# A change to a kernel

A Trainium2 kernel in raw Bass. Each change is traced through the code before it is run; then its result is given, and at the end why.

## The inputs

From the reference program:

~~~python
kernel_name = 'mk_cond_seq_d2_seqx_r2_886ad0'
~~~

The reference program's inputs, by name, type and shape:

~~~text
x: float32 [8, 512, 512]
cond_2048: float32 [8, 1024]
mask_BxS_ik0: int32 [8, 512]
mask_BxSx1_fk1: float32 [8, 512, 1]
L0_cond_norm_scale: float32 [512]
L0_cond_norm_bias: float32 [512]
L0_cond_Wq: float32 [512, 512]
L0_cond_bq: float32 [512]
L0_cond_Wk: float32 [512, 512]
L0_cond_bk: float32 [512]
L0_cond_Wv: float32 [512, 512]
L0_cond_bv: float32 [512]
L0_cond_film_emb_W: float32 [1024, 1024]
L0_cond_film_emb_b: float32 [1024]
L0_cond_film_norm_scale: float32 [512]
L0_cond_film_norm_bias: float32 [512]
L0_cond_film_out_W: float32 [512, 512]
L0_cond_film_out_b: float32 [512]
L1_cond_ln_w: float32 [512]
L1_cond_ln_b: float32 [512]
L1_cond_Wq: float32 [512, 512]
L1_cond_bq: float32 [512]
L1_cond_Wk: float32 [512, 512]
L1_cond_bk: float32 [512]
L1_cond_Wv: float32 [512, 512]
L1_cond_bv: float32 [512]
L1_cond_W_emb: float32 [1024, 1024]
L1_cond_b_emb: float32 [1024]
L1_cond_ln2_w: float32 [512]
L1_cond_ln2_b: float32 [512]
L1_cond_W_out: float32 [512, 512]
L1_cond_b_out: float32 [512]
~~~

## The kernel

This version passes the check below. Parts that the changes do not touch are left out, as marked.

~~~python
from contextlib import ExitStack
import concourse.bass as bass
from concourse import mybir
F32 = mybir.dt.float32
F32R = mybir.dt.float32r
I32 = mybir.dt.int32
ALU = mybir.AluOpType
ACT = mybir.ActivationFunctionType
AX_X = mybir.AxisListType.X
P = 128
BATCHES, SEQ, DIM, EMB = 8, 512, 512, 1024
TILES = SEQ // P
CHUNKS = DIM // P
EMB_CHUNKS = EMB // P
LAYERS = 2
HEADS = (16, 8)
ITERS = LAYERS * BATCHES
EPS = 1e-5
MASKED_0 = -1e30
MASKED_1 = -1e6
Q, K, V, O = range(4)
SPLIT_ORDER = (K, V, Q, O)
FILM_PARTS = 4
RAW_PARTS = ([("weights", 0, m) for m in (K, V, Q)] + [("film", 0, n) for n in range(FILM_PARTS)]
             + [("weights", 0, O)] + [("film", 1, n) for n in range(FILM_PARTS)]
             + [("weights", 1, m) for m in SPLIT_ORDER])
RAW_BEFORE_0, RAW_IN_0, RAW_IN_LAST_0 = 3, 10, 15
FILM_AT = (O, K)
VCOLS = P + 2
BCOLS = P + 4
GROUP = 256
PARAMS = (5 + 2) * CHUNKS
LN_SCALE, LN_BIAS, BK, FILM_SCALE, FILM_BIAS, FILM_EMB_BIAS = (r * CHUNKS for r in range(6))
def build_program(nc, a, out):
    with ExitStack() as ctx:
        def sb(name, shape, dt=F32):
            return ctx.enter_context(nc.sbuf_tensor(name, shape, dt))
        def sem(name):
            return ctx.enter_context(nc.semaphore(name))
        x_mid = nc.dram_tensor("x_between_layers", [BATCHES, SEQ, DIM], F32).ap()
        def rows(ap, b):
            return ap[b, :, :].rearrange("(p t) d -> p t d", t=TILES) if isinstance(b, int) else \
                ap[bass.ds(b, 1), :, :].rearrange("a (p t) d -> (a p) t d", t=TILES)
# ... lines 44 to 47 left out
        raw = sb("raw_weights", [P, 2 * CHUNKS, DIM])
        bias_q = sb("bias_q", [P, DIM])
        bias_v = sb("bias_v", [P, CHUNKS, P])
        bias_o = sb("bias_o", [P, DIM])
        param_in = sb("param_in", [PARAMS, LAYERS, P])
        params = sb("params", [P, LAYERS, PARAMS])
        ident = sb("ident", [P, P])
        ones = sb("ones", [P, P], F32R)
        head_blocks = [sb(f"head_blocks_{n}", [P, P]) for n in range(LAYERS)]
        minus_half = sb("minus_half", [P, TILES])
        table_scratch = sb("table_scratch", [P, 2])
        mask_top = sb("mask_top", [P, BATCHES])
        masked_in = sb("masked_in", [P, BATCHES, TILES], I32)
# ... lines 61 to 65 left out
        x_in = sb("x_in", [P, TILES, DIM])
        x_res = sb("x_res", [P, TILES, DIM])
        x_stats = sb("x_stats", [P, TILES, 6])
        x_moments = sb("x_moments", [P, TILES, 2])
        x_var = sb("x_var", [P, TILES])
        x_rstd = sb("x_rstd", [P, TILES])
        xT = sb("xT", [P, 2, SEQ])
        xT_high = sb("xT_high", [P, CHUNKS, SEQ], F32R)
        xT_low = sb("xT_low", [P, CHUNKS, SEQ], F32R)
        k_max = sb("k_max", [P, DIM])
        k_top = sb("k_top", [P, 3, CHUNKS])
        k_shift = sb("k_shift", [P, CHUNKS, P], F32R)
        k_shift_rows = sb("k_shift_rows", [P, DIM])
# ... lines 79 to 99 left out
        psum_t = ctx.enter_context(nc.psum_tensor("psum_t", [P, 2, CHUNKS, P], F32))
        psum_w = ctx.enter_context(nc.psum_tensor("psum_w", [P, 2, DIM], F32))
        psum_k = ctx.enter_context(nc.psum_tensor("psum_k", [P, TILES, DIM], F32))
# ... lines 103 to 106 left out
        film_psum = psum_t[:, 1, :, :].rearrange("p a (c b) -> p (a c) b", b=2 * BATCHES)[:, 0:2 * CHUNKS, :]
        condition_psum = psum_w[:, 1, P:P + EMB_CHUNKS * BATCHES].rearrange("p (c b) -> p c b", b=BATCHES)
        def y_psum_of(t):
            at = CHUNKS * (t % 2)
            return quads[:, at:at + CHUNKS, :]
        params_loaded = [sem("params_loaded_0"), sem("params_loaded_1")]
        params_turned, params_ready = sem("params_turned"), sem("params_ready")
        masks_loaded, consts_step, masks_step = sem("masks_loaded"), sem("consts_step"), sem("masks_step")
        emb_loaded, emb_silu, emb_turned, emb_parts_ready = (
            sem("emb_loaded"), sem("emb_silu"), sem("emb_turned"), sem("emb_parts_ready"))
        film_high_ready, film_low_ready, film_used, film_copied, film_turned, film_step = (
            sem("film_high_ready"), sem("film_low_ready"), sem("film_used"), sem("film_copied"),
            sem("film_turned"), sem("film_step"))
        raw_loaded = [sem("raw_loaded_0"), sem("raw_loaded_1")]
        mask_rows_loaded, mask_top_step = [sem("mask_rows_loaded_0"), sem("mask_rows_loaded_1")], sem("mask_top_step")
        bias_q_loaded, bias_v_loaded, bias_v_ready, bias_o_loaded = (
            sem("bias_q_loaded"), sem("bias_v_loaded"), sem("bias_v_ready"), sem("bias_o_loaded"))
        w_high_ready, w_low_ready = sem("w_high_ready"), sem("w_low_ready")
        x_tile_loaded = [sem(f"x_tile_loaded_{t}") for t in range(TILES)]
        x_loaded, x_stats_done, x_moments_done, x_scale_done, xn_ready = (
            sem("x_loaded"), sem("x_stats_done"), sem("x_moments_done"), sem("x_scale_done"), sem("xn_ready"))
        xT_psum, xT_ready, xT_high_ready, xT_low_ready = (
            sem("xT_psum"), sem("xT_ready"), sem("xT_high_ready"), sem("xT_low_ready"))
        k_psum, k_max_done, k_max_turned, k_top_step, k_shift_ready = (
            sem("k_psum"), sem("k_max_done"), sem("k_max_turned"), sem("k_top_step"), sem("k_shift_ready"))
        k_shift_spread, k_shift_rows_ready, k_shifted, k_exp_ready = (
            sem("k_shift_spread"), sem("k_shift_rows_ready"), sem("k_shifted"), sem("k_exp_ready"))
        v_psum, v_ready, v_masks_ready = sem("v_psum"), sem("v_ready"), sem("v_masks_ready")
# ... lines 135 to 138 left out
        qT_psum, qT_ready = sem("qT_psum"), sem("qT_ready")
# ... lines 140 to 148 left out
        minus_half_ready, head_blocks_ready = sem("minus_half_ready"), sem("head_blocks_ready")
        waits_passed = sem("waits_passed")
        MASK_STEPS = 6
        HEAD_BLOCK_PIECES = sum(2 + 2 * (h // CHUNKS) for h in HEADS)
        ATT_STEPS = 3 + CHUNKS
        FILM_STEPS = 6
        block = ctx.enter_context(nc.Block())
        def film_slot(layer, part):
            n = RAW_PARTS.index(("film", layer, part))
            return raw[:, n % 2 * CHUNKS:(n % 2 + 1) * CHUNKS, :], raw_loaded[n % 2], 16 * (n // 2 + 1)
        mask_rows = [m[:, :, :] for m in (y, x_res)]
        def wait_apart(eng, semaphore, value):
            eng.wait_ge(semaphore, value)
            eng.sem_inc(waits_passed, 1)
        def run_iterations(eng, iteration, output_stage):
            for layer in range(LAYERS):
                first, last = layer * BATCHES, layer * BATCHES + BATCHES - 1
                iteration(layer, first, first > 0, True)
                with eng.Fori(first + 1, last) as i:
                    iteration(layer, i, True, True)
                iteration(layer, last, True, last + 1 < ITERS)
            output_stage(LAYERS - 1, ITERS - 1)
        def fixed(i, value):
            return isinstance(i, int) and i == value
        def residual_of(j):
            return x_in if fixed(j, ITERS - 1) else x_res
        def gated_of(j):
            return (xT_high, xT_low) if fixed(j, ITERS - 1) else (gT_high, gT_low)
        LAST_0, FIRST_1 = BATCHES - 1, BATCHES
        @block.sync
        def _(sp):
            def key(layer, name):
                return a[("L0_cond_", "L1_cond_")[layer] + name]
            def load_raw(n):
                kind, layer, part = RAW_PARTS[n]
                if n >= 2:
                    kind_before = RAW_PARTS[n - 2][0]
                    used = sum(p[0] == kind_before for p in RAW_PARTS[:n - 1])
                    if kind_before == "film":
                        sp.wait_ge(film_low_ready, CHUNKS * used)
                    else:
                        sp.wait_ge(w_low_ready, CHUNKS * used)
                slot = raw[:, n % 2 * CHUNKS:(n % 2 + 1) * CHUNKS, :]
                if kind == "film":
                    weights = key(layer, ("film_emb_W", "W_emb")[layer])[
                        part % 2 * EMB // 2:(part % 2 + 1) * EMB // 2, part // 2 * DIM:(part // 2 + 1) * DIM]
                else:
                    weights = key(layer, NAMES[layer][part])
                sp.dma_start(slot, weights.rearrange("(c p) n -> p c n", p=P)).then_inc(raw_loaded[n % 2], 16)
            def load_x(i, layer):
                if layer:
                    sp.wait_ge(stored, 16 * (i - BATCHES + 1))
                sp.dma_start(x_in[:, :, :], rows(source[layer], i - BATCHES * layer)).then_inc(x_loaded, 16)
            def load_bias(layer, m, to, loaded):
                sp.dma_start(to, key(layer, BIAS_NAMES[layer][m]).partition_broadcast(P)).then_inc(loaded, 16)
            def load_params(layer):
                at = 0
                for name in PARAM_NAMES[layer]:
                    n = a[name].shape[0] // P
                    sp.dma_start(param_in[at:at + n, layer, :], a[name].rearrange("(c p) -> c p", p=P))\
                      .then_inc(params_loaded[layer], 16)
                    at += n
            bias_v_row = bias_v[:, :, :].rearrange("p g n -> p (g n)")
            for t in range(TILES):
                sp.dma_start(x_in[:, t, :], rows(source[0], 0)[:, t, :]).then_inc(x_tile_loaded[t], 16)
            load_raw(0)
            load_params(0)
            sp.dma_start(emb, a["cond_2048"]).then_inc(emb_loaded, 16)
            load_params(1)
            sp.dma_start(masked_in[:, :, :], a["mask_BxS_ik0"].rearrange("b (p t) -> p b t", t=TILES))\
              .then_inc(masks_loaded, 16)
            sp.dma_start(v_mask[:, BATCHES:ITERS, :],
                         a["mask_BxSx1_fk1"].rearrange("b (p t) o -> p b (t o)", t=TILES)).then_inc(masks_loaded, 16)
            load_raw(1)
            load_bias(0, Q, bias_q[:, :], bias_q_loaded)
# ... lines 224 to 227 left out
            for n in range(2):
                sp.dma_start(mask_rows[n], a["mask_BxSx1_fk1"][n * half:(n + 1) * half, :, 0].partition_broadcast(P))\
                  .then_inc(mask_rows_loaded[n], 16)
            def iteration(layer, i, with_output, with_next):
                if fixed(i, FIRST_1):
                    load_raw(RAW_IN_LAST_0)
                if with_next:
                    sp.wait_ge(xT_psum, CHUNKS * (i + 1))
                    load_x(i + 1, 1 if fixed(i, LAST_0) else layer)
                else:
                    sp.wait_ge(xT_psum, CHUNKS * ITERS)
                    sp.dma_start(x_in[:, :, :], rows(source[layer], i - BATCHES * layer)).then_inc(last_res_loaded, 16)
                if fixed(i, 0):
                    for n in range(RAW_BEFORE_0, RAW_IN_0):
                        load_raw(n)
                if with_output:
                    sp.wait_ge(mask_top_step, 2)
                    load_residual(0 if fixed(i, FIRST_1) else layer, i - 1)
                if fixed(i, LAST_0):
                    for n in range(RAW_IN_0, RAW_IN_LAST_0):
                        load_raw(n)
                    sp.wait_ge(q_biased, TILES * BATCHES)
                    load_bias(1, Q, bias_q[:, :], bias_q_loaded)
                    sp.wait_ge(att_built, BATCHES)
                    load_bias(1, V, bias_v_row, bias_v_loaded)
                if with_output:
                    store(0 if fixed(i, FIRST_1) else layer, i - 1)
                if fixed(i, FIRST_1):
                    sp.wait_ge(res_biased, TILES * BATCHES)
                    load_bias(1, O, bias_o[:, :], bias_o_loaded)
            def load_residual(layer, j):
                sp.dma_start(x_res[:, :, :], rows(source[layer], j - BATCHES * layer)).then_inc(res_loaded, 16)
            def store(layer, j):
                sp.wait_ge(o_added, TILES * (j + 1))
                sp.dma_start(rows(target[layer], j - BATCHES * layer), x_res[:, :, :]).then_inc(stored, 16)
                wait_apart(sp, stored, 16 * (j + 1))
            def output_stage(layer, j):
                for t in range(TILES):
                    sp.wait_ge(o_added, TILES * j + t + 1)
                    sp.dma_start(rows(target[layer], j - BATCHES * layer)[:, t, :], residual_of(j)[:, t, :])\
                      .then_inc(last_stored, 16)
            run_iterations(sp, iteration, output_stage)
            sp.wait_ge(stored, 16 * (ITERS - 1))
            sp.wait_ge(last_stored, 16 * TILES)
        @block.tensor
        def _(pe):
# ... lines 274 to 284 left out
            def project(tiles, m, done, before=None):
                split_products(tiles, xT_high, xT_low, m, done, before)
            def weights_split(layer, n):
                pe.wait_ge(w_high_ready, CHUNKS * (4 * layer + n + 1))
                pe.wait_ge(w_low_ready, CHUNKS * (4 * layer + n + 1))
            def film_part(layer, part):
                if part == 0:
                    if layer:
                        pe.wait_ge(gate_ready, CHUNKS * LAST_0)
                    else:
                        pe.wait_ge(xT_ready, CHUNKS)
                    pe.wait_ge(emb_parts_ready, 2)
                if part == 2:
                    pe.wait_ge(film_copied, 2 * layer + 1)
                for c in range(CHUNKS):
                    pe.wait_ge(film_low_ready, CHUNKS * (FILM_PARTS * layer + part) + c + 1)
                    for weights in (w_high, w_low):
                        first, last = part % 2 == c == 0 and weights is w_high, part % 2 and c == CHUNKS - 1
                        mm = pe.matmul(film_rows_psum, emb_parts[:, part % 2 * CHUNKS + c, :],
                                       weights[FILM_AT[layer]][:, c, :], start=first,
                                       stop=bool(last and weights is w_low))
                    mm.then_inc(film_used, 1)
            def turn_film(layer):
                pe.wait_ge(film_copied, 2 * layer + 2)
                for c in range(2 * CHUNKS):
                    mm = pe.transpose(film_psum[:, c, :], film_rows[:, c * P:(c + 1) * P],
                                      ident[0:2 * BATCHES, 0:2 * BATCHES])
                mm.then_inc(film_turned, 1)
            def turn_x(i, c):
                if c == 0:
                    pe.wait_ge(xn_ready, TILES * (i + 1))
                if c >= 2:
                    pe.wait_ge(xT_ready, CHUNKS * i + c - 1)
                elif not fixed(i, 0):
                    pe.wait_ge(qT_ready, TILES * (i - 1) + c + 3)
                for t in range(TILES):
                    mm = pe.transpose(psum_t[:, c % 2, t, :], x_in[:, t, c * P:(c + 1) * P], ident[:, :])
                mm.then_inc(xT_psum, 1)
            def turn_y(j, c):
                if c == 0:
                    pe.wait_ge(yn_ready, TILES * (j + 1))
                if c < 2:
                    pe.wait_ge(xT_ready, CHUNKS * (min(j + 2, ITERS) if isinstance(j, int) else j + 2) - 1 + c)
                else:
                    pe.wait_ge(gate_ready, CHUNKS * j + c - 1)
                for t in range(TILES):
                    mm = pe.transpose(psum_t[:, c % 2, t, :], y[:, t, c * P:(c + 1) * P], ident[:, :])
                mm.then_inc(yT_psum, 1)
            def out_projection(layer, j, *tiles):
                def gate_split(c):
                    pe.wait_ge(g_low_ready, CHUNKS * j + c + 1)
                if 0 in tiles:
                    weights_split(layer, 3)
                if tiles[-1] >= 2 or fixed(j, ITERS - 1):
                    pe.wait_ge(o_added, TILES * j + tiles[-1] - 1)
                else:
                    pe.wait_ge(q_biased, TILES * (j + 1) + tiles[-1] + 3)
                split_products([(t, psum_w[:, t % 2, :]) for t in tiles], *gated_of(j), O, o_psum,
                               gate_split if 0 in tiles else None)
            def output_stage(layer, j):
                turn_y(j, 2)
                turn_y(j, 3)
                out_projection(layer, j, 0, 1)
                out_projection(layer, j, 2)
                out_projection(layer, j, 3)
            def turn_params(layer):
                pe.wait_ge(params_loaded[layer], 16 * len(PARAM_NAMES[layer]))
                pe.transpose(psum_w[:, layer, 0:PARAMS], param_in[:, layer, :], ident[0:PARAMS, 0:PARAMS])\
                  .then_inc(params_turned, 1)
            def turn_condition():
                pe.wait_ge(emb_silu, 1)
                for c in range(EMB_CHUNKS):
                    mm = pe.transpose(condition_psum[:, c, :],
                                      emb[:, c * P:(c + 1) * P], ident[0:BATCHES, 0:BATCHES])
                mm.then_inc(emb_turned, 1)
            pe.wait_ge(consts_step, 3)
            turn_params(0)
            for c in range(CHUNKS):
                turn_x(0, c)
            def iteration(layer, i, with_output, with_next):
                with_film, layer_film = fixed(i, 0) or fixed(i, LAST_0), int(fixed(i, LAST_0))
                def k_ready(c):
                    if fixed(i, 0):
                        pe.wait_ge(w_low_ready, c + 1)
                    pe.wait_ge(xT_low_ready, CHUNKS * i + c + 1)
                if fixed(i, FIRST_1):
                    weights_split(1, 0)
# ... lines 372 to 434 left out
                def turn_att():
                    pe.wait_ge(att_built, i + 1)
                    for g in range(CHUNKS):
                        mm = pe.transpose(att_turned_psum[:, g, :], att_of[layer][:, g, 0:P], ident[:, :])
                    mm.then_inc(att_turned, 1)
                def turn_q(t):
                    pe.wait_ge(q_exp_ready, TILES * i + t + 1)
                    if t == 0:
                        pe.wait_ge(k_shift_rows_ready, i + 1)
                    elif t == 1:
                        if with_film:
                            pe.wait_ge(film_step, FILM_STEPS * layer_film + 1)
                        elif with_output:
                            pe.wait_ge(gate_ready, CHUNKS * i)
                        else:
                            pe.wait_ge(xT_ready, CHUNKS * i + 4)
                    else:
                        pe.wait_ge(qT_ready, TILES * i + t - 1)
                    for c in range(CHUNKS):
                        mm = pe.transpose(psum_t[:, t % 2, c, :], q[:, t, c * P:(c + 1) * P], ident[:, :])
                    mm.then_inc(qT_psum, 1)
                def attend(t):
                    pe.wait_ge(qT_ready, TILES * i + t + 1)
                    if t == 0:
                        pe.wait_ge(att_ready, i + 1)
                    if t >= 2:
                        pe.wait_ge(y_ready, TILES * i + t - 1)
                    for g in range(CHUNKS):
                        mm = pe.matmul(y_psum_of(t)[:, g, 0:BCOLS], qT[:, t, g, :], att_of[layer][:, g, :],
                                       start=True, stop=True)
                    mm.then_inc(y_psum, 1)
                out_layer = 0 if fixed(i, FIRST_1) else layer
                if with_output:
# ... lines 468 to 476 left out
                turn_q(0)
                turn_q(1)
                if with_output and with_next:
                    out_projection(out_layer, i - 1, 2)
                turn_q(2)
                turn_q(3)
                if with_next and not with_output:
                    turn_x(i + 1, 0)
                    turn_x(i + 1, 1)
                attend(0)
                attend(1)
                if with_next:
                    if with_output:
                        turn_x(i + 1, 0)
                        turn_x(i + 1, 1)
                        out_projection(out_layer, i - 1, 3)
                    turn_x(i + 1, 2)
                attend(2)
                if with_next:
                    turn_x(i + 1, 3)
                attend(3)
                if not with_next:
                    out_projection(out_layer, i - 1, 1)
                    out_projection(out_layer, i - 1, 2)
                    turn_y(i, 0)
                    turn_y(i, 1)
# ... lines 503 to 505 left out
        def _(dve):
            m0, m1 = slice(0, BATCHES), slice(BATCHES, ITERS)
            def next_x(i):
                if not fixed(i, 0):
                    dve.wait_ge(x_loaded, 16 * i)
                for t in range(TILES):
                    if fixed(i, 0):
                        dve.wait_ge(x_tile_loaded[t], 16)
                    dve.bn_stats(x_stats[:, t, :], x_in[:, t, :]).then_inc(x_stats_done, 1)
                for t in range(TILES):
                    wait_apart(dve, x_stats_done, TILES * i + t + 1)
                    dve.bn_aggr(x_moments[:, t, :], x_stats[:, t, :]).then_inc(x_moments_done, 1)
            def next_xn(i):
                dve.wait_ge(x_scale_done, 2 * (i + 1))
                dve.wait_ge(x_moments_done, TILES * (i + 1))
                for t in range(TILES):
                    dve.tensor_scalar(x_in[:, t, :], x_in[:, t, :], x_moments[:, t, 0:1], x_rstd[:, t:t + 1],
                                      ALU.subtract, ALU.mult).then_inc(xn_ready, 1)
            def split_weight(layer, n, c):
                m = SPLIT_ORDER[n]
                slot = RAW_PARTS.index(("weights", layer, m)) % 2
                dve.wait_ge(w_high_ready, CHUNKS * (4 * layer + n) + c + 1)
                dve.tensor_tensor(w_low[m][:, c, :], raw[:, slot * CHUNKS + c, :], w_high[m][:, c, :], ALU.subtract)\
                   .then_inc(w_low_ready, 1)
            def split_weights(layer, n):
                for c in range(CHUNKS):
                    split_weight(layer, n, c)
            def split_first_x(c):
                dve.wait_ge(xT_high_ready, c + 1)
                dve.tensor_tensor(xT_low[:, c, :], xT[:, c % 2, :], xT_high[:, c, :], ALU.subtract)\
                   .then_inc(xT_low_ready, 1)
            def v_bias_blocks(layer):
                dve.wait_ge(bias_v_loaded, 16 * (layer + 1))
                dve.wait_ge(head_blocks_ready, HEAD_BLOCK_PIECES)
                dve.tensor_tensor(bias_v[:, :, :], bias_v[:, :, :],
                                  head_blocks[layer][:, :].unsqueeze(1).to_broadcast([P, CHUNKS, P]), ALU.mult)\
                   .then_inc(bias_v_ready, 1)
            def copy_params(layer):
                dve.wait_ge(params_turned, layer + 1)
                dve.tensor_copy(params[:, layer, :], psum_w[:, layer, 0:PARAMS]).then_inc(params_ready, 1)
            def greatest_masks(n):
                half = BATCHES // 2
                dve.wait_ge(mask_rows_loaded[n], 16)
                dve.tensor_reduce(mask_top[:, n * half:(n + 1) * half], mask_rows[n], AX_X, ALU.max)\
                   .then_inc(mask_top_step, 1)
# ... lines 551 to 581 left out
            def split_film(layer, part):
                slot = film_slot(layer, part)[0]
                high, low = w_high[FILM_AT[layer]], w_low[FILM_AT[layer]]
                for c in range(CHUNKS):
                    dve.wait_ge(film_high_ready, CHUNKS * (FILM_PARTS * layer + part) + c + 1)
                    dve.tensor_tensor(low[:, c, :], slot[:, c, :], high[:, c, :], ALU.subtract)\
                       .then_inc(film_low_ready, 1)
            def copy_film_rows(layer, half):
                dve.wait_ge(film_used, CHUNKS * (FILM_PARTS * layer + 2 * half + 2))
                dve.tensor_copy(film_rows[:, half * DIM:(half + 1) * DIM], film_rows_psum).then_inc(film_copied, 1)
# ... lines 592 to 595 left out
                def param(r):
                    return params[:, layer, r:r + CHUNKS].unsqueeze(2).to_broadcast([P, CHUNKS, BATCHES])
# ... lines 598 to 618 left out
            def split_gate(j, c):
                dve.wait_ge(g_high_ready, CHUNKS * j + c + 1)
                high, low = gated_of(j)
                dve.tensor_tensor(low[:, c, :], gate[:, c % 2, :], high[:, c, :], ALU.subtract)\
                   .then_inc(g_low_ready, 1)
            def add_residual(j, t):
                dve.wait_ge(o_psum, TILES * j + t + 1)
                dve.wait_ge(res_biased, TILES * j + t + 1)
                x_sum = residual_of(j)[:, t, :]
                dve.tensor_tensor(x_sum, x_sum, psum_w[:, t % 2, :], ALU.add).then_inc(o_added, 1)
            def output_stage(layer, j):
                split_gate(j, 2)
                split_gate(j, 3)
                for t in range(TILES):
                    add_residual(j, t)
            def iteration(layer, i, with_output, with_next):
# ... lines 635 to 669 left out
                dve.wait_ge(k_top_step, 3 * i + 2)
                dve.tensor_tensor(k_top[:, 2, :], bias_k, k_top[:, 1, :], ALU.subtract).then_inc(k_top_step, 1)
                dve.wait_ge(k_top_step, 3 * i + 3)
                dve.tensor_tensor(k_shift[:, :, :], ident[:, :].unsqueeze(1).to_broadcast([P, CHUNKS, P]),
# ... lines 674 to 689 left out
                       .then_inc(q_biased, 1)
                    dve.wait_ge(q_biased, TILES * i + t + 1)
                    dve.tensor_reduce(q_max[:, t, 0:heads], q[:, t, :].rearrange("p (h e) -> p h e", e=width),
                                      AX_X, ALU.max).then_inc(q_max_done, 1)
                    if with_film and t == 0:
                        split_film(layer_film, 1)
                if with_film:
                    copy_film_rows(layer_film, 0)
                    split_film(layer_film, 2)
                if with_next:
                    next_xn(i + 1)
                if fixed(i, 0):
                    split_film(0, 3)
                dve.wait_ge(att_done, i + 1)
                dve.tensor_copy(att_sums[:, :, :], att_psum[:, :, P:VCOLS]).then_inc(att_step, 1)
                dve.wait_ge(att_step, ATT_STEPS * i + 1)
                dve.reciprocal(att_scale[:, 0, :], att_sums[:, :, 0]).then_inc(att_step, 1)
# ... lines 707 to 714 left out
                for g in range(CHUNKS):
                    mm = dve.scalar_tensor_tensor(out=att[:, g, 0:P], in0=bias_v[:, g, :],
                                                  scalar=att_scale[:, 1, g:g + 1], in1=att[:, g, 0:P],
                                                  op0=ALU.mult, op1=ALU.add)
                mm.then_inc(att_ready if layer else att_built, 1)
                if fixed(i, LAST_0):
                    split_film(1, 3)
# ... lines 722 to 772 left out
        def _(act):
            def split_weights(layer, n):
                m = SPLIT_ORDER[n]
                at = RAW_PARTS.index(("weights", layer, m))
                act.wait_ge(raw_loaded[at % 2], 16 * (at // 2 + 1))
                if m == FILM_AT[layer]:
                    act.wait_ge(film_used, CHUNKS * FILM_PARTS * (layer + 1))
                if layer:
                    act.wait_ge({K: k_psum, V: v_psum, Q: q_psum, O: o_psum}[m], TILES * BATCHES)
                for c in range(CHUNKS):
                    act.copy(w_high[m][:, c, :], raw[:, at % 2 * CHUNKS + c, :]).then_inc(w_high_ready, 1)
            def split_film(layer, part):
                slot, loaded, count = film_slot(layer, part)
                act.wait_ge(loaded, count)
                before = CHUNKS * (FILM_PARTS * layer + part - 1)
                for c in range(CHUNKS):
                    if before >= 0:
                        act.wait_ge(film_used, before + c + 1)
                    act.copy(w_high[FILM_AT[layer]][:, c, :], slot[:, c, :]).then_inc(film_high_ready, 1)
            def scale_x(i, layer):
                for c in range(CHUNKS):
                    act.wait_ge(xT_psum, CHUNKS * i + c + 1)
                    if c >= 2:
                        act.wait_ge(xT_low_ready, CHUNKS * i + c - 1)
                    act.activation(xT[:, c % 2, :], psum_t[:, c % 2, :, :].rearrange("p t s -> p (t s)"),
                                   ACT.Identity, scale=params[:, layer, LN_SCALE + c:LN_SCALE + c + 1],
                                   bias=params[:, layer, LN_BIAS + c:LN_BIAS + c + 1]).then_inc(xT_ready, 1)
                    act.wait_ge(xT_ready, CHUNKS * i + c + 1)
                    act.copy(xT_high[:, c, :], xT[:, c % 2, :]).then_inc(xT_high_ready, 1)
            def preload_silu():
                act.activation(table_scratch[:, 1:2], table_scratch[:, 0:1], ACT.Silu).then_inc(table_loaded, 1)
            act.wait_ge(table_loaded, 1)
            preload_silu()
            split_weights(0, 0)
            act.wait_ge(params_ready, 1)
            scale_x(0, 0)
            act.wait_ge(emb_loaded, 16)
            act.activation(emb, emb, ACT.Silu).then_inc(emb_silu, 1)
            split_weights(0, 1)
            split_weights(0, 2)
            def activate(j, c):
# ... lines 814 to 817 left out
                act.activation(gate[:, c % 2, :], psum_t[:, c % 2, :, :].rearrange("p t s -> p (t s)"), ACT.Silu,
                               scale=film_scale[:, cond, c:c + 1].rearrange("p a c -> p (a c)"),
                               bias=film_shift[:, cond, c:c + 1].rearrange("p a c -> p (a c)")).then_inc(gate_ready, 1)
                act.wait_ge(gate_ready, CHUNKS * j + c + 1)
                act.copy(gated_of(j)[0][:, c, :], gate[:, c % 2, :]).then_inc(g_high_ready, 1)
            def output_stage(layer, j):
                for c in range(CHUNKS):
                    activate(j, c)
            def iteration(layer, i, with_output, with_next):
                with_film, layer_film = fixed(i, 0) or fixed(i, LAST_0), int(fixed(i, LAST_0))
                if with_output:
                    for c in range(CHUNKS):
                        activate(i - 1, c)
                def mask_v(t):
                    act.wait_ge(v_psum, TILES * i + t + 1)
                    act.activation(v[:, t, :, 0:P], psum_w[:, t % 2, :].rearrange("p (g n) -> p g n", g=CHUNKS),
                                   ACT.Copy, scale=v_mask[:, bass.ds(i, 1), t:t + 1].rearrange("p a t -> p (a t)"))\
                       .then_inc(v_ready, 1)
                if fixed(i, 0):
                    act.wait_ge(masks_step, MASK_STEPS)
                mask_v(0)
                if with_film:
                    split_film(layer_film, 0)
                mask_v(1)
                mask_v(2)
                act.wait_ge(k_shift_spread, i + 1)
                act.copy(k_shift_rows[:, :], psum_t[:, 0, :, :].rearrange("p c n -> p (c n)"))\
                   .then_inc(k_shift_rows_ready, 1)
                mask_v(3)
                for t in range(TILES):
                    act.wait_ge(k_shifted, TILES * i + t + 1)
                    act.activation(k_exp[:, t, :], k_exp[:, t, :], ACT.Exp,
                                   bias=k_mask[:, bass.ds(i, 1), t:t + 1].rearrange("p a t -> p (a t)"))\
                       .then_inc(k_exp_ready, 1)
                if with_film:
                    split_film(layer_film, 1)
                for t in range(TILES):
                    act.wait_ge(q_shifted, TILES * i + t + 1)
                    act.activation(q[:, t, :], q[:, t, :], ACT.Exp).then_inc(q_exp_ready, 1)
                    if with_film and t == 2:
                        split_film(layer_film, 2)
                if with_film:
                    split_film(layer_film, 3)
                for t in range(TILES):
                    act.wait_ge(qT_psum, TILES * i + t + 1)
                    act.copy(qT[:, t, :, :], psum_t[:, t % 2, :, :]).then_inc(qT_ready, 1)
                    if fixed(i, LAST_0) and t == 1:
                        split_weights(1, 0)
                if with_next:
                    scale_x(i + 1, 1 if fixed(i, LAST_0) else layer)
                act.wait_ge(table_loaded, i + 2)
                preload_silu()
                if fixed(i, 0):
                    split_weights(0, 3)
                if fixed(i, LAST_0):
                    split_weights(1, 1)
                    split_weights(1, 2)
                if fixed(i, FIRST_1):
                    split_weights(1, 3)
            run_iterations(act, iteration, output_stage)
        @block.gpsimd
        def _(pool):
            def scale_of(moments, var, rstd, count, done, i):
                wait_apart(pool, count, TILES * (i + 1))
                pool.tensor_scalar(var[:, :], moments[:, :, 1], EPS, None, ALU.add).then_inc(done, 1)
                pool.wait_ge(done, 2 * i + 1)
                pool.tensor_tensor(rstd[:, :], var[:, :], minus_half[:, :], ALU.pow).then_inc(done, 1)
            def split_x(i):
                for c in range(CHUNKS):
                    pool.wait_ge(xT_high_ready, CHUNKS * i + c + 1)
                    pool.tensor_tensor(xT_low[:, c, :], xT[:, c % 2, :], xT_high[:, c, :], ALU.subtract)\
                        .then_inc(xT_low_ready, 1)
            pool.memset(ident[:, :], 0.0).then_inc(consts_step, 1)
            pool.memset(ones[:, :].bitcast(F32), 1.0).then_inc(consts_step, 1)
            pool.wait_ge(consts_step, 2)
            pool.affine_select(out=ident[:, :], in_=ident[:, :], compare_op=ALU.not_equal, fill=1.0,
                               base=0, pattern=[[-1, P]], channel_multiplier=1).then_inc(consts_step, 1)
            pool.wait_ge(minus_half_ready, 1)
            scale_of(x_moments, x_var, x_rstd, x_moments_done, x_scale_done, 0)
            pieces = 0
            for layer in range(LAYERS):
# ... lines 899 to 903 left out
                for piece, value in steps:
                    pool.memset(piece, value).then_inc(head_blocks_ready, 1)
                    pieces += 1
                    pool.wait_ge(head_blocks_ready, pieces)
            pool.wait_ge(masks_step, MASK_STEPS)
            pool.wait_ge(bias_o_loaded, 16)
            def bias_residual(j):
                if fixed(j, ITERS - 1):
                    pool.wait_ge(last_res_loaded, 16)
                else:
                    pool.wait_ge(res_loaded, 16 * (j + 1))
                for t in range(TILES):
                    x_biased = residual_of(j)[:, t, :]
                    pool.tensor_tensor(x_biased, x_biased, bias_o[:, :], ALU.add)\
                        .then_inc(res_biased, 1)
            def output_stage(layer, j):
                bias_residual(j)
            def iteration(layer, i, with_output, with_next):
                width = DIM // HEADS[layer]
                if not fixed(i, 0):
                    pool.wait_ge(att_done, i)
                for n, table in enumerate((sum_mask, v_mask)):
                    row = table[:, bass.ds(i, 1), :].rearrange("p a t -> p (a t)")
                    pool.tensor_copy(v[:, :, :, P + n], row.unsqueeze(2).to_broadcast([P, TILES, CHUNKS]))\
                        .then_inc(v_masks_ready, 1)
                if with_next:
                    scale_of(x_moments, x_var, x_rstd, x_moments_done, x_scale_done, i + 1)
                if with_output:
                    bias_residual(i - 1)
                for t in range(TILES):
                    pool.wait_ge(q_max_done, TILES * i + t + 1)
                    rows_q = q[:, t, :].rearrange("p (h e) -> p h e", e=width)
                    pool.tensor_tensor(rows_q, rows_q, q_max[:, t, 0:HEADS[layer]].unsqueeze(2)
                                       .to_broadcast([P, HEADS[layer], width]), ALU.subtract).then_inc(q_shifted, 1)
                if with_next:
                    split_x(i + 1)
                scale_of(y_moments, y_var, y_rstd, y_moments_done, y_scale_done, i)
                if fixed(i, FIRST_1):
                    pool.wait_ge(bias_o_loaded, 32)
            run_iterations(pool, iteration, output_stage)
NAMES = ({Q: "Wq", K: "Wk", V: "Wv", O: "film_out_W"}, {Q: "Wq", K: "Wk", V: "Wv", O: "W_out"})
BIAS_NAMES = ({Q: "bq", K: "bk", V: "bv", O: "film_out_b"}, {Q: "bq", K: "bk", V: "bv", O: "b_out"})
PARAM_NAMES = (
    ("L0_cond_norm_scale", "L0_cond_norm_bias", "L0_cond_bk", "L0_cond_film_norm_scale", "L0_cond_film_norm_bias",
     "L0_cond_film_emb_b"),
    ("L1_cond_ln_w", "L1_cond_ln_b", "L1_cond_bk", "L1_cond_ln2_w", "L1_cond_ln2_b", "L1_cond_b_emb"),
)
def kernel(**inputs):
    import numpy as np
    import concourse.bacc as bacc
    from concourse.bass_utils import run_bass_kernel_spmd
    nc = bacc.Bacc("TRN2", target_bir_lowering=False, num_devices=1)
    arrays, aps = {}, {}
    for name, value in inputs.items():
        value = np.ascontiguousarray(value)
        arrays[f"in_{name}"] = value
        aps[name] = nc.dram_tensor(f"in_{name}", value.shape, mybir.dt.from_np(value.dtype),
                                   kind="ExternalInput").ap()
    out = nc.dram_tensor("out_x", (BATCHES, SEQ, DIM), F32, kind="ExternalOutput").ap()
    build_program(nc, aps, out)
    result = run_bass_kernel_spmd(nc, [arrays], core_ids=[0])
    return result.results[0]["out_x"]
~~~

## The check

Each version is built for the chip and then run in the instruction-level simulator with its race detector on. The run must end, and the outputs must be finite and agree with the reference within bounds. A version can fail by a data race, a semaphore race, a deadlock, NaN or inf, wrong values, a read of memory that it has not written, or a refusal by the build. The simulator fills memory that was never written with NaN and refuses most reads of bytes that still belong to an earlier tile.

## Change 1, to the kernel above

~~~diff
--- before.py
+++ after.py
@@ -29,8 +29,10 @@
 VCOLS = P + 2
 BCOLS = P + 4
 GROUP = 256
-PARAMS = (5 + 2) * CHUNKS
-LN_SCALE, LN_BIAS, BK, FILM_SCALE, FILM_BIAS, FILM_EMB_BIAS = (r * CHUNKS for r in range(6))
+QUADS, QUAD = 4, 32
+PARAMS = (3 + 2) * CHUNKS
+BK, FILM_SCALE, FILM_BIAS, FILM_EMB_BIAS = (r * CHUNKS for r in range(4))
+LN_SCALE, LN_BIAS = range(2)
 def build_program(nc, a, out):
     with ExitStack() as ctx:
         def sb(name, shape, dt=F32):
@@ -51,6 +53,7 @@
         bias_o = sb("bias_o", [P, DIM])
         param_in = sb("param_in", [PARAMS, LAYERS, P])
         params = sb("params", [P, LAYERS, PARAMS])
+        ln_params = sb("ln_params", [P, LAYERS, 2, CHUNKS])
         ident = sb("ident", [P, P])
         ones = sb("ones", [P, P], F32R)
         head_blocks = [sb(f"head_blocks_{n}", [P, P]) for n in range(LAYERS)]
@@ -69,7 +72,8 @@
         x_moments = sb("x_moments", [P, TILES, 2])
         x_var = sb("x_var", [P, TILES])
         x_rstd = sb("x_rstd", [P, TILES])
-        xT = sb("xT", [P, 2, SEQ])
+        x_quads = sb("x_quads", [P, TILES, QUADS, P])
+        x_turned = x_in
         xT_high = sb("xT_high", [P, CHUNKS, SEQ], F32R)
         xT_low = sb("xT_low", [P, CHUNKS, SEQ], F32R)
         k_max = sb("k_max", [P, DIM])
@@ -110,6 +114,7 @@
             at = CHUNKS * (t % 2)
             return quads[:, at:at + CHUNKS, :]
         params_loaded = [sem("params_loaded_0"), sem("params_loaded_1")]
+        ln_params_loaded = sem("ln_params_loaded")
         params_turned, params_ready = sem("params_turned"), sem("params_ready")
         masks_loaded, consts_step, masks_step = sem("masks_loaded"), sem("consts_step"), sem("masks_step")
         emb_loaded, emb_silu, emb_turned, emb_parts_ready = (
@@ -125,6 +130,7 @@
         x_tile_loaded = [sem(f"x_tile_loaded_{t}") for t in range(TILES)]
         x_loaded, x_stats_done, x_moments_done, x_scale_done, xn_ready = (
             sem("x_loaded"), sem("x_stats_done"), sem("x_moments_done"), sem("x_scale_done"), sem("xn_ready"))
+        x_dealt, x_turned_ready = sem("x_dealt"), sem("x_turned_ready")
         xT_psum, xT_ready, xT_high_ready, xT_low_ready = (
             sem("xT_psum"), sem("xT_ready"), sem("xT_high_ready"), sem("xT_low_ready"))
         k_psum, k_max_done, k_max_turned, k_top_step, k_shift_ready = (
@@ -192,9 +198,12 @@
                 if kind == "film":
                     weights = key(layer, ("film_emb_W", "W_emb")[layer])[
                         part % 2 * EMB // 2:(part % 2 + 1) * EMB // 2, part // 2 * DIM:(part // 2 + 1) * DIM]
+                    weights = weights.rearrange("(c p) n -> p c n", p=P)
+                elif part == O:
+                    weights = key(layer, NAMES[layer][part]).rearrange("(c p) n -> p c n", p=P)
                 else:
-                    weights = key(layer, NAMES[layer][part])
-                sp.dma_start(slot, weights.rearrange("(c p) n -> p c n", p=P)).then_inc(raw_loaded[n % 2], 16)
+                    weights = key(layer, NAMES[layer][part]).rearrange("(p c) n -> p c n", p=P)
+                sp.dma_start(slot, weights).then_inc(raw_loaded[n % 2], 16)
             def load_x(i, layer):
                 if layer:
                     sp.wait_ge(stored, 16 * (i - BATCHES + 1))
@@ -208,12 +217,24 @@
                     sp.dma_start(param_in[at:at + n, layer, :], a[name].rearrange("(c p) -> c p", p=P))\
                       .then_inc(params_loaded[layer], 16)
                     at += n
+            def load_ln_params(layer):
+                for n, name in enumerate(LN_NAMES[layer]):
+                    sp.dma_start(ln_params[:, layer, n, :], a[name].rearrange("(p c) -> p c", p=P))\
+                      .then_inc(ln_params_loaded, 16)
+            def deal_x(i):
+                sp.wait_ge(xn_ready, TILES * (i + 1))
+                for at in range(QUADS):
+                    for b in range(QUADS):
+                        sp.dma_start(x_quads[at * QUAD:(at + 1) * QUAD, :, b, :],
+                                     x_in[b * QUAD:(b + 1) * QUAD, :, at * P:(at + 1) * P]).then_inc(x_dealt, 16)
             bias_v_row = bias_v[:, :, :].rearrange("p g n -> p (g n)")
             for t in range(TILES):
                 sp.dma_start(x_in[:, t, :], rows(source[0], 0)[:, t, :]).then_inc(x_tile_loaded[t], 16)
             load_raw(0)
+            load_ln_params(0)
             load_params(0)
             sp.dma_start(emb, a["cond_2048"]).then_inc(emb_loaded, 16)
+            load_ln_params(1)
             load_params(1)
             sp.dma_start(masked_in[:, :, :], a["mask_BxS_ik0"].rearrange("b (p t) -> p b t", t=TILES))\
               .then_inc(masks_loaded, 16)
@@ -231,20 +252,27 @@
             def iteration(layer, i, with_output, with_next):
                 if fixed(i, FIRST_1):
                     load_raw(RAW_IN_LAST_0)
+                sp.wait_ge(xT_low_ready, CHUNKS * (i + 1))
                 if with_next:
-                    sp.wait_ge(xT_psum, CHUNKS * (i + 1))
                     load_x(i + 1, 1 if fixed(i, LAST_0) else layer)
                 else:
-                    sp.wait_ge(xT_psum, CHUNKS * ITERS)
                     sp.dma_start(x_in[:, :, :], rows(source[layer], i - BATCHES * layer)).then_inc(last_res_loaded, 16)
                 if fixed(i, 0):
-                    for n in range(RAW_BEFORE_0, RAW_IN_0):
+                    for n in range(RAW_BEFORE_0, RAW_BEFORE_0 + 3):
                         load_raw(n)
                 if with_output:
                     sp.wait_ge(mask_top_step, 2)
                     load_residual(0 if fixed(i, FIRST_1) else layer, i - 1)
                 if fixed(i, LAST_0):
-                    for n in range(RAW_IN_0, RAW_IN_LAST_0):
+                    for n in range(RAW_IN_0, RAW_IN_0 + 2):
+                        load_raw(n)
+                if with_next:
+                    deal_x(i + 1)
+                if fixed(i, 0):
+                    for n in range(RAW_BEFORE_0 + 3, RAW_IN_0):
+                        load_raw(n)
+                if fixed(i, LAST_0):
+                    for n in range(RAW_IN_0 + 2, RAW_IN_LAST_0):
                         load_raw(n)
                     sp.wait_ge(q_biased, TILES * BATCHES)
                     load_bias(1, Q, bias_q[:, :], bias_q_loaded)
@@ -310,21 +338,20 @@
                     mm = pe.transpose(film_psum[:, c, :], film_rows[:, c * P:(c + 1) * P],
                                       ident[0:2 * BATCHES, 0:2 * BATCHES])
                 mm.then_inc(film_turned, 1)
-            def turn_x(i, c):
+            def turn_first_x(c):
                 if c == 0:
-                    pe.wait_ge(xn_ready, TILES * (i + 1))
+                    pe.wait_ge(xn_ready, TILES)
                 if c >= 2:
-                    pe.wait_ge(xT_ready, CHUNKS * i + c - 1)
-                elif not fixed(i, 0):
-                    pe.wait_ge(qT_ready, TILES * (i - 1) + c + 3)
-                for t in range(TILES):
-                    mm = pe.transpose(psum_t[:, c % 2, t, :], x_in[:, t, c * P:(c + 1) * P], ident[:, :])
+                    pe.wait_ge(xT_ready, c - 1)
+                for t in range(TILES):
+                    mm = pe.transpose(psum_t[:, c % 2, t, :],
+                                      x_in[:, t, :].rearrange("p (n c) -> p c n", c=CHUNKS)[:, c, :], ident[:, :])
                 mm.then_inc(xT_psum, 1)
             def turn_y(j, c):
                 if c == 0:
                     pe.wait_ge(yn_ready, TILES * (j + 1))
                 if c < 2:
-                    pe.wait_ge(xT_ready, CHUNKS * (min(j + 2, ITERS) if isinstance(j, int) else j + 2) - 1 + c)
+                    pe.wait_ge(qT_ready, TILES * j + c + 3)
                 else:
                     pe.wait_ge(gate_ready, CHUNKS * j + c - 1)
                 for t in range(TILES):
@@ -360,7 +387,7 @@
             pe.wait_ge(consts_step, 3)
             turn_params(0)
             for c in range(CHUNKS):
-                turn_x(0, c)
+                turn_first_x(c)
             def iteration(layer, i, with_output, with_next):
                 with_film, layer_film = fixed(i, 0) or fixed(i, LAST_0), int(fixed(i, LAST_0))
                 def k_ready(c):
@@ -480,20 +507,11 @@
                     out_projection(out_layer, i - 1, 2)
                 turn_q(2)
                 turn_q(3)
-                if with_next and not with_output:
-                    turn_x(i + 1, 0)
-                    turn_x(i + 1, 1)
                 attend(0)
                 attend(1)
-                if with_next:
-                    if with_output:
-                        turn_x(i + 1, 0)
-                        turn_x(i + 1, 1)
-                        out_projection(out_layer, i - 1, 3)
-                    turn_x(i + 1, 2)
+                if with_next and with_output:
+                    out_projection(out_layer, i - 1, 3)
                 attend(2)
-                if with_next:
-                    turn_x(i + 1, 3)
                 attend(3)
                 if not with_next:
                     out_projection(out_layer, i - 1, 1)
@@ -521,6 +539,12 @@
                 for t in range(TILES):
                     dve.tensor_scalar(x_in[:, t, :], x_in[:, t, :], x_moments[:, t, 0:1], x_rstd[:, t:t + 1],
                                       ALU.subtract, ALU.mult).then_inc(xn_ready, 1)
+            def turn_next_x(i):
+                dve.wait_ge(x_dealt, 16 * QUADS * QUADS * i)
+                for c in range(CHUNKS):
+                    dve.transpose(x_turned[:, c, :].rearrange("p (t j) -> p t j", j=QUAD),
+                                  x_quads[:, :, :, :].rearrange("p t b (f c) -> p c (t b) f", c=CHUNKS)[:, c])\
+                       .then_inc(x_turned_ready, 1)
             def split_weight(layer, n, c):
                 m = SPLIT_ORDER[n]
                 slot = RAW_PARTS.index(("weights", layer, m)) % 2
@@ -532,7 +556,7 @@
                     split_weight(layer, n, c)
             def split_first_x(c):
                 dve.wait_ge(xT_high_ready, c + 1)
-                dve.tensor_tensor(xT_low[:, c, :], xT[:, c % 2, :], xT_high[:, c, :], ALU.subtract)\
+                dve.tensor_tensor(xT_low[:, c, :], x_turned[:, c, :], xT_high[:, c, :], ALU.subtract)\
                    .then_inc(xT_low_ready, 1)
             def v_bias_blocks(layer):
                 dve.wait_ge(bias_v_loaded, 16 * (layer + 1))
@@ -693,11 +717,13 @@
                                       AX_X, ALU.max).then_inc(q_max_done, 1)
                     if with_film and t == 0:
                         split_film(layer_film, 1)
+                    if with_next and t == 0:
+                        next_xn(i + 1)
                 if with_film:
                     copy_film_rows(layer_film, 0)
                     split_film(layer_film, 2)
                 if with_next:
-                    next_xn(i + 1)
+                    turn_next_x(i + 1)
                 if fixed(i, 0):
                     split_film(0, 3)
                 dve.wait_ge(att_done, i + 1)
@@ -791,20 +817,23 @@
                     act.copy(w_high[FILM_AT[layer]][:, c, :], slot[:, c, :]).then_inc(film_high_ready, 1)
             def scale_x(i, layer):
                 for c in range(CHUNKS):
-                    act.wait_ge(xT_psum, CHUNKS * i + c + 1)
-                    if c >= 2:
-                        act.wait_ge(xT_low_ready, CHUNKS * i + c - 1)
-                    act.activation(xT[:, c % 2, :], psum_t[:, c % 2, :, :].rearrange("p t s -> p (t s)"),
-                                   ACT.Identity, scale=params[:, layer, LN_SCALE + c:LN_SCALE + c + 1],
-                                   bias=params[:, layer, LN_BIAS + c:LN_BIAS + c + 1]).then_inc(xT_ready, 1)
+                    if fixed(i, 0):
+                        act.wait_ge(xT_psum, c + 1)
+                        turned = psum_t[:, c % 2, :, :].rearrange("p t s -> p (t s)")
+                    else:
+                        act.wait_ge(x_turned_ready, CHUNKS * (i - 1) + c + 1)
+                        turned = x_turned[:, c, :]
+                    act.activation(x_turned[:, c, :], turned,
+                                   ACT.Identity, scale=ln_params[:, layer, LN_SCALE, c:c + 1],
+                                   bias=ln_params[:, layer, LN_BIAS, c:c + 1]).then_inc(xT_ready, 1)
                     act.wait_ge(xT_ready, CHUNKS * i + c + 1)
-                    act.copy(xT_high[:, c, :], xT[:, c % 2, :]).then_inc(xT_high_ready, 1)
+                    act.copy(xT_high[:, c, :], x_turned[:, c, :]).then_inc(xT_high_ready, 1)
             def preload_silu():
                 act.activation(table_scratch[:, 1:2], table_scratch[:, 0:1], ACT.Silu).then_inc(table_loaded, 1)
             act.wait_ge(table_loaded, 1)
             preload_silu()
             split_weights(0, 0)
-            act.wait_ge(params_ready, 1)
+            act.wait_ge(ln_params_loaded, 16 * 2 * LAYERS)
             scale_x(0, 0)
             act.wait_ge(emb_loaded, 16)
             act.activation(emb, emb, ACT.Silu).then_inc(emb_silu, 1)
@@ -858,13 +887,13 @@
                         split_film(layer_film, 2)
                 if with_film:
                     split_film(layer_film, 3)
+                if with_next:
+                    scale_x(i + 1, 1 if fixed(i, LAST_0) else layer)
                 for t in range(TILES):
                     act.wait_ge(qT_psum, TILES * i + t + 1)
                     act.copy(qT[:, t, :, :], psum_t[:, t % 2, :, :]).then_inc(qT_ready, 1)
                     if fixed(i, LAST_0) and t == 1:
                         split_weights(1, 0)
-                if with_next:
-                    scale_x(i + 1, 1 if fixed(i, LAST_0) else layer)
                 act.wait_ge(table_loaded, i + 2)
                 preload_silu()
                 if fixed(i, 0):
@@ -885,7 +914,7 @@
             def split_x(i):
                 for c in range(CHUNKS):
                     pool.wait_ge(xT_high_ready, CHUNKS * i + c + 1)
-                    pool.tensor_tensor(xT_low[:, c, :], xT[:, c % 2, :], xT_high[:, c, :], ALU.subtract)\
+                    pool.tensor_tensor(xT_low[:, c, :], x_turned[:, c, :], xT_high[:, c, :], ALU.subtract)\
                         .then_inc(xT_low_ready, 1)
             pool.memset(ident[:, :], 0.0).then_inc(consts_step, 1)
             pool.memset(ones[:, :].bitcast(F32), 1.0).then_inc(consts_step, 1)
@@ -943,10 +972,10 @@
             run_iterations(pool, iteration, output_stage)
 NAMES = ({Q: "Wq", K: "Wk", V: "Wv", O: "film_out_W"}, {Q: "Wq", K: "Wk", V: "Wv", O: "W_out"})
 BIAS_NAMES = ({Q: "bq", K: "bk", V: "bv", O: "film_out_b"}, {Q: "bq", K: "bk", V: "bv", O: "b_out"})
+LN_NAMES = (("L0_cond_norm_scale", "L0_cond_norm_bias"), ("L1_cond_ln_w", "L1_cond_ln_b"))
 PARAM_NAMES = (
-    ("L0_cond_norm_scale", "L0_cond_norm_bias", "L0_cond_bk", "L0_cond_film_norm_scale", "L0_cond_film_norm_bias",
-     "L0_cond_film_emb_b"),
-    ("L1_cond_ln_w", "L1_cond_ln_b", "L1_cond_bk", "L1_cond_ln2_w", "L1_cond_ln2_b", "L1_cond_b_emb"),
+    ("L0_cond_bk", "L0_cond_film_norm_scale", "L0_cond_film_norm_bias", "L0_cond_film_emb_b"),
+    ("L1_cond_bk", "L1_cond_ln2_w", "L1_cond_ln2_b", "L1_cond_b_emb"),
 )
 def kernel(**inputs):
     import numpy as np
~~~

### Trace

1. The hunks in order.
- Constants: `PARAMS` falls from 28 to 20, the row offsets are renumbered, and `QUADS, QUAD = 4, 32` appear.
- Buffers: `ln_params` [P,2,2,4] is new. `xT` [P,2,512] is replaced by `x_quads` [P,4,4,128] and the alias `x_turned = x_in`.
- Semaphores: `ln_params_loaded`, `x_dealt` and `x_turned_ready` are new.
- `load_raw`: K, V and Q weights load as "(p c) n", while film and O keep "(c p) n".
- SP: `load_ln_params` and `deal_x` are added. The reload of `x_in` now waits on `xT_low_ready`, and the raw loads are split around the deal.
- PE: `turn_x` becomes `turn_first_x`, and later turns are removed. `turn_y` waits on `qT_ready`.
- DVE: `turn_next_x` is added, `next_xn` moves after the first q tile, and `split_first_x` reads `x_turned`.
- ACT: `scale_x` writes `x_turned[:, c, :]` and moves ahead of the qT copies.
- Pool: `split_x` reads `x_turned`. The name lists are regrouped.

2. Parameters. Rows are now bk 4, scale 4, bias 4 and the film embedding bias 8, which makes 20 = `PARAMS`. Offsets 0, 4, 8, 12 match `PARAM_NAMES`. Four DMAs add 16 each to `ln_params_loaded`, and ACT waits 16*2*2 = 64, the full total, so partial completions cannot satisfy it.

3. Layout of the contraction. Does column 4n+c land on partition n of chunk c everywhere? Weights "(p c) n" put row 4p+c at chunk c. LN scale "(p c)" agrees. `turn_first_x` takes "p (n c) -> p c n" at c, giving 128 columns 4n+c. These agree for K, V and Q, and O keeps the old layout with y's unchanged chunking.

4. The dealt path. `deal_x` puts x_in[b*32+r, t, at*128+k] at x_quads[at*32+r, t, b, k]. The transpose of each 32×32 block reads f with k = 4f+c. It writes partition at*32+f, column (t*4+b)*32+r. Partition n = at*32+f therefore holds column 4n+c, and the free index is t*128+row, the same as the PSUM path. The Trainium skill gives the VectorE transpose as independent 32×32 blocks, which fits this deal. The 4-D view merges (t b) with strides 512 and 128, which is regular.

5. Deal counts. Sixteen DMAs add 256 per deal. The first deal is for i=1, so `x_dealt` must reach 256*1 for `turn_next_x(1)`, 256*8 for i=8 and 256*15 = 3840 for i=15. Each wait is the total of all deals issued by then, because deal i+1 is behind `xT_low_ready` of i. No later deal can fill the count early. `x_turned` overwrites `x_in` only after every deal has read it. `x_turned_ready` waits are 4*(i-1)+c+1: 1 to 4 for i=1 and 57 to 60 for i=15, matching 4 per turn.

6. Order on SP at i=0. `load_raw` 3, 4 and 5 precede `deal_x(1)`. The deal needs `xn_ready` 8, which `next_xn(1)` gives after DVE's `split_film(0,1)`, part n=4, already loaded. `turn_next_x` follows `split_film(0,2)`, n=5, also loaded. Part n=6 comes after the deal, and DVE's `split_film(0,3)` comes after the turn. At i=7 parts 10 and 11 precede the deal, and the unseen film lines fix the rest. No printed cycle appears.

7. Later iterations of the alias. For i≥1 ACT reads `x_turned[:, c, :]` and writes the same chunk in place after DVE's signal for chunk c. DVE's turn of chunk c+1 writes x_in[:, c+1, :] and reads `x_quads`, a different buffer. Pool reads chunk c after `xT_high_ready`, and SP reloads only after `xT_low_ready` 4*(i+1). That path closes.

8. First x, i=0. Does the in-place alias hold on the PE path? `x_in[:, t, c * P:...]` became `x_in[:, t, :].rearrange("p (n c) -> p c n", c=CHUNKS)[:, c, :]` over all t. Thus every `turn_first_x(c)` reads all four tiles x_in[:, 0..3, :]. ACT's `scale_x(0, 0)` waits `act.wait_ge(xT_psum, c + 1)` and writes `act.activation(x_turned[:, c, :], turned, ...)`. That is x_in[:, c, :], all 512 columns.

9. Trip by trip.
- PE c=0 reads tiles 0 to 3 and raises `xT_psum` to 1. ACT may then write x_in[:, 0, :].
- PE c=1 has no wait of its own: `c == 0` covers `xn_ready` and `c >= 2` covers `xT_ready`. It reads x_in[:, 0, :] at columns 4n+1 while ACT's write is released by `xT_psum` 1.
- Does anything make ACT wait for c=1? ACT's earlier waits are `table_loaded`, `raw_loaded[0]` and `ln_params_loaded`. None follows `turn_first_x(1)`, so read and write are unordered.

10. Continuation. PE c=2 waits `xT_ready` 1, which is the completion of that ACT write. It then reads x_in[:, 0, :] columns 4n+2, which now hold scaled, turned chunk 0 rather than normalised rows. PE c=3 waits `xT_ready` 2 and finds tiles 0 and 1 overwritten. ACT's chunk 2 write is released by `xT_psum` 3, against the c=3 read of tile 2, again unordered. Chunk 3 is written only after all reads. In the earlier code the target was the separate `xT`, so no transpose read it back.

11. `turn_y` for j: c=0 waits `qT_ready` 4j+3 and c=1 waits 4j+4. These are the last reads of each `psum_t` half by the qT copies, which suits reuse of the halves. `turn_q(1)` at i=0 and i=7 waits on the film step, partly left out.

12. Weighing. The c=1 read of x_in[:, 0, :] against ACT's chunk 0 write has no edge in either direction, and it occurs at the start of the kernel. The values of c=2 and c=3 would also be wrong on every schedule, but the run's race detector meets the unordered pair before outputs are compared. A build refusal of the strided transpose operand is a smaller possibility. The forecast is a data race on `x_in`, through the name `x_turned`, in the first iteration.

Verdict before the run: it fails with a data race (chance of passing: 3 in 100).

### Result

The version failed with a data race.

~~~text
RaceCondition: Single-core race (core 0)
WRITE(x_in) without proper synchronization with prior op READ(x_in) which is PE instruction #6, but this WRITE is only synchronized with PE instructions through #5.
Prior Instruction I-326 :  PE Matmult out=[dt.float32@psum_t_set+512:[[1024, 128], [1, 128]]] in=[dt.float32@ident_set:[[128, 128], [1, 128]], dt.float32@x_in_set+1:[[2048, 128], [4, 128]]] start_tensor_calc=True stop_tensor_calc=True is_transpose=True tile_size=(128, 128) tile_position=(0, 0) 
Current Instruction I-3683 : ACT Activation wait:S[xT_psum]>=1 out=[dt.float32@x_in_set:[[2048, 128], [1, 512]]] in=[dt.float32@psum_t_set:[[1024, 128], [1, 512]], dt.float32@ln_params_set+4:[[16, 128], [1, 1]], dt.float32@ln_params_set:[[16, 128], [1, 1]], 0] func=ActivationFunctionType.Identity  update:S[xT_ready]++1
~~~

## Trying a fix

Steps 8 to 10 found this. PE instruction #6, I-326, is the c=1 transpose of tile 0: `x_in_set+1`, step 4. I-3683 is ACT's chunk 0 write into `x_in`, after `xT_psum>=1`, ordered only through PE #5. The first x needs another target; `x_quads` is free until `deal_x(1)`.

~~~diff
--- before.py
+++ after.py
@@ -557,5 +557,6 @@
             def split_first_x(c):
                 dve.wait_ge(xT_high_ready, c + 1)
-                dve.tensor_tensor(xT_low[:, c, :], x_turned[:, c, :], xT_high[:, c, :], ALU.subtract)\
+                first_x = x_quads[:, c, :, :].rearrange("p b k -> p (b k)")
+                dve.tensor_tensor(xT_low[:, c, :], first_x, xT_high[:, c, :], ALU.subtract)\
                    .then_inc(xT_low_ready, 1)
             def v_bias_blocks(layer):
@@ -821,12 +822,13 @@
                         act.wait_ge(xT_psum, c + 1)
                         turned = psum_t[:, c % 2, :, :].rearrange("p t s -> p (t s)")
+                        scaled = x_quads[:, c, :, :].rearrange("p b k -> p (b k)")
                     else:
                         act.wait_ge(x_turned_ready, CHUNKS * (i - 1) + c + 1)
-                        turned = x_turned[:, c, :]
-                    act.activation(x_turned[:, c, :], turned,
+                        turned = scaled = x_turned[:, c, :]
+                    act.activation(scaled, turned,
                                    ACT.Identity, scale=ln_params[:, layer, LN_SCALE, c:c + 1],
                                    bias=ln_params[:, layer, LN_BIAS, c:c + 1]).then_inc(xT_ready, 1)
                     act.wait_ge(xT_ready, CHUNKS * i + c + 1)
-                    act.copy(xT_high[:, c, :], x_turned[:, c, :]).then_inc(xT_high_ready, 1)
+                    act.copy(xT_high[:, c, :], scaled).then_inc(xT_high_ready, 1)
             def preload_silu():
                 act.activation(table_scratch[:, 1:2], table_scratch[:, 0:1], ACT.Silu).then_inc(table_loaded, 1)
~~~

All four first transposes now read an untouched `x_in`, while ACT and DVE use `x_quads`, which costs no space. SP waits for `xT_low_ready` 4 before it issues `deal_x(1)`, and that count follows DVE's reads, ACT's copies and PE's last transpose. The later in-place path stays as it was. The remaining risk is a second fault that the early race hid, likely in the film order or in waits among the left-out lines. Chance of passing: 77 in 100.

The patched version passed the check.

The pass confirms that `x_quads` takes the first scaled x without a race in the simulator; the patched version was not run on a chip. It cures the fault and adds no wait. The later in-place path stays, and nothing of the change is given up. The forecast's "All four first transposes" are four groups of four, sixteen transposes. Its risk in left-out lines was a guess, and no second fault appeared.

## Why change 1 failed

The rule comes from the message: a write needs synchronization with the prior read, and here the prior reads of each tile are spread over all four groups of transposes. A wait for the first group therefore frees no tile. Before the change `scale_x` wrote to the separate `xT`, so no wait had to protect `x_in` from ACT.

A chip would be harmed. The c=2 group waits `xT_ready` 1, so by the code it reads tile 0 after it is overwritten, whatever the timing (not run).

The trace in hindsight. Steps 8 and 9 decided it. Step 10 rightly follows the overwrite to wrong operands at c=2 and c=3.

Step 7 speaks of i≥1, and there it holds: the patched version keeps the in-place write on those trips.

Step 6 rested on left-out film lines. The patched version keeps that order, and also the layout, the deal counts and the `turn_y` waits of steps 3, 4, 5 and 11, so its pass settles those doubts for the simulator.

To carry over. When a change drops a scratch buffer and writes a result in place over its source, list every later read of that source: if each output chunk gathers from all input tiles, a wait for the first chunk does not free the first tile.
